# A change to a kernel

A Trainium2 kernel in Tile for eight cores. Each change is traced through the code before it is run; then its result is given, and at the end why.

## The inputs

From the reference program:

~~~python
kernel_name = 'mk_macaron_d1_jaxref_r8_2b5938'
~~~

The reference program's inputs, by name, type and shape, before any split over the cores:

~~~text
L0_attn_x: bfloat16 [8, 1024, 128]
L0_attn_Wq: bfloat16 [128, 128]
L0_attn_bq: bfloat16 [128]
L0_attn_Wk: bfloat16 [128, 128]
L0_attn_bk: bfloat16 [128]
L0_attn_Wv: bfloat16 [128, 128]
L0_attn_bv: bfloat16 [128]
L0_attn_Wo: bfloat16 [128, 128]
L0_attn_bo: bfloat16 [128]
L0_ffn_W_in: bfloat16 [128, 128]
L0_ffn_in_norm_w: bfloat16 [128]
L0_ffn_Wr: bfloat16 [8, 128]
L0_ffn_expert_bias: bfloat16 [8]
L0_ffn_Wg: bfloat16 [8, 512, 128]
L0_ffn_Wu: bfloat16 [8, 512, 128]
L0_ffn_Wd: bfloat16 [8, 128, 512]
L0_ffn_enorm_w: bfloat16 [8, 128]
L0_ffn_out_norm_w: bfloat16 [128]
L0_ffn_W_out: bfloat16 [128, 128]
~~~

## The kernel

This version passes the check below. Parts that the changes do not touch are left out, as marked.

~~~python
import einops
import numpy as np
import concourse.bass as bass
from concourse import mybir
from concourse.dve_ops import TENSOR_TENSOR_REDUCE
from concourse.kernels.custom_comms.mesh import tile_mesh_allgather_device
BF = mybir.dt.bfloat16
F16 = mybir.dt.float16
F32 = mybir.dt.float32
U16 = mybir.dt.uint16
U32 = mybir.dt.uint32
I32 = mybir.dt.int32
AF = mybir.ActivationFunctionType
ALU = mybir.AluOpType
AX = mybir.AxisListType
ET = mybir.EngineType
T = 4
N = T * 128
NCH = 8 // T
HN = 516 if T == 4 else 258
HC = HN // 16 + 1
NREG = 4
BIAS = {(0, 7): -30000.0} | {(1, i): 20000.0 for i in range(7)}
YD = range(8)
U = 2 * T
C = (2 * N + 128) // 16
RND = 1.5 * 2.0 ** 27
EPS = 1.1920928955078125e-07
def input_shard_spec():
    return {"L0_attn_x": (("core_a", "core_b", "hbm"), None, None)}
class _T:
    def __init__(self, shape, dtype, tag, bufs, space, parent=None):
        self.shape, self.dtype, self.tag, self.bufs, self.space, self.parent = shape, dtype, tag, bufs, space, parent
        self.real = None
        self.accs, self.users = [], []
    def __getitem__(self, key):
        n = int(np.prod(self.shape[1:]))
        return _V(self, [], np.broadcast_to(np.arange(n, dtype=np.int16).reshape([1] + list(self.shape[1:])), self.shape))[key]
class _DS:
    def __init__(self, hold, i, n):
        self.hold, self.i, self.n = hold, i, n
class _V:
    def __init__(self, tile, ops, dummy, est=None, deps=()):
        self.tile, self.ops, self.dummy, self.est, self.deps = tile, ops, dummy, est, tuple(deps)
    @property
    def shape(self):
        return self.dummy.shape
    def _n(self, op, dummy, est=None, deps=()):
        return _V(self.tile, self.ops + [op], dummy, est or self.est, self.deps + tuple(deps))
    def __getitem__(self, key):
        ks = key if isinstance(key, tuple) else (key,)
        deps = [k.hold for k in ks if isinstance(k, _DS)]
        dk = tuple(slice(0, k.n) if isinstance(k, _DS) else k for k in ks)
        return self._n(("get", ks), self.dummy[dk], deps=deps)
    def rearrange(self, pat, **kw):
        return self._n(("rearrange", pat, kw), einops.rearrange(self.dummy, pat, **kw))
    def unsqueeze(self, i):
        return self._n(("unsqueeze", i), np.expand_dims(self.dummy, i))
    def broadcast_to(self, shape):
        return self._n(("broadcast_to", shape), np.broadcast_to(self.dummy, shape))
    def shape_from_register(self, reg):
        return self._n(("shape", reg), self.dummy, est=36 * T, deps=[reg.hold])
    @property
    def mask(self):
        if self.dummy is None or self.deps:
            return -1
        m = np.zeros(int(np.prod(self.tile.shape[1:])), np.uint8)
        m[self.dummy[0].ravel()] = 1
        return int.from_bytes(np.packbits(m).tobytes(), "big")
    @property
    def n(self):
        return self.est or int(np.prod(self.dummy.shape[1:]))
class _Hold(_T):
    def __init__(self):
        super().__init__([1, 1], None, "hold", 1, None)
        self.val = None
class _Reg:
    def __init__(self, eng, i, hold):
        self.eng, self.i, self.hold = eng, i, hold
class _Op:
    pass
class _Eng:
    def __init__(self, rec, name):
        self._rec, self._name = rec, name
    def __getattr__(self, meth):
        def call(*a, **k):
            outs = [k[n] for n in ("out", "accum_out") if isinstance(k.get(n), _V)]
            dram_out = "out" in k and not outs
            if "out" not in k:
                outs.append(a[0])
            oid = {id(o) for o in outs}
            ins = [v for v in list(a) + list(k.values()) if isinstance(v, _V) and id(v) not in oid]
            rec = self._rec
            eng = getattr(rec.nc, self._name)
            def fn():
                with rec.nc.allow_low_precision(reason="sums of one slot number and zeros"):
                    getattr(eng, meth)(*[rec.res(v) for v in a], **{n: rec.res(v) for n, v in k.items()})
            dur, lat = rec.cost(self._name, meth, outs, ins, a, k)
            rec.add(self._name, dur, lat, fn, ins, outs, k.get("func") or (a[2] if meth == "activation" else None), dma=meth.startswith("dma_start"))
        return call
class _Rec:
    def __init__(self, tc, sb, ps):
        self.tc, self.nc, self.pools = tc, tc.nc, {"sb": sb, "ps": ps}
        self.ops = []
        self.grp = None
        self.chain, self.stage, self.reserve, self.lastdma, self.bias = 0, 0, 0, {}, BIAS
        for e in ("vector", "scalar", "tensor", "gpsimd", "sync"):
            setattr(self, e, _Eng(self, e))
    def res(self, v):
        if isinstance(v, _V):
            ap = self.real(v.tile)
            for op in v.ops:
                if op[0] == "get":
                    key = tuple(bass.ds(k.hold.val[k.i], k.n) if isinstance(k, _DS) else k for k in op[1])
                    ap = ap[key if len(key) > 1 else key[0]]
                elif op[0] == "rearrange":
                    ap = ap.rearrange(op[1], **op[2])
                elif op[0] == "shape":
                    ap = ap.shape_from_register(getattr(self.nc, op[1].eng).shape_register(op[1].i))
                else:
                    ap = getattr(ap, op[0])(op[1])
            return ap
        return v
    def real(self, t):
        if t.parent is not None:
            p, a, b = t.parent
            return self.real(p)[:, a:b]
        if t.real is None:
            t.real = self.pools[t.space].tile(t.shape, t.dtype, name=t.tag, bufs=t.bufs)
        return t.real
    def cost(self, eng, meth, outs, ins, a, k):
        n = outs[0].n if outs else 0
        psum = any(v.tile.space == "ps" for v in list(ins) + outs)
        if eng == "tensor":
            f32 = any(v.tile.dtype == F32 for v in ins) and meth == "matmul"
            return max(27, n * (0.43 if outs[0].est else 0.84)) * (4 if f32 else 1), 185
        if eng == "vector":
            ni = max([n] + [v.n for v in ins])
            bf = all(v.tile.dtype in (BF, F16) for v in list(ins) + outs)
            rate = 1.04
            if meth == "tensor_tensor" and bf and not psum:
                rate = 0.52
            if meth in ("tensor_scalar", "tensor_copy", "memset") and not psum:
                rate = 0.27 if bf else 0.52
            ptr = 60 if meth in ("tensor_scalar", "scalar_tensor_tensor") and any(v.n == 1 for v in ins) else 0
            return 67 + ni * rate + ptr, 130
        if eng == "scalar":
# ... lines 148 to 152 left out
            return c, 150
        if eng == "gpsimd":
            if meth == "indirect_copy":
                return 95 + 1.389 * ins[0].n, 80
# ... lines 157 to 162 left out
    def begin(self):
        self.grp = []
    def end(self):
        g, self.grp = self.grp, None
        fns = [x[3] for x in g]
        outs = [o for x in g for o in x[5]]
        ids = {id(o.tile) for o in outs}
        self.add(g[0][0], sum(x[1] for x in g), max(x[2] for x in g), lambda: [f() for f in fns], [v for x in g for v in x[4] if id(v.tile) not in ids], outs)
    def add(self, eng, dur, lat, fn, ins, outs, func=None, dma=False):
# ... lines 172 to 175 left out
        o.i, o.eng, o.dur, o.lat, o.fn, o.func = len(self.ops), eng, dur, lat, fn, func
        o.deps, o.tiles, o.soft = set(), [], []
        acc = []
        for v in list(ins) + [_V(d, [], None) for v in list(ins) + list(outs) for d in v.deps]:
            m = v.mask
            o.deps.update(i for i, k, w in v.tile.accs if w and k & m)
            acc.append((v.tile, (o.i, m, False)))
        for v in outs:
            m = v.mask
            o.deps.update(i for i, k, w in v.tile.accs if k & m or w and eng == "tensor" and v.tile.tag == "f")
            acc.append((v.tile, (o.i, m, True)))
        for t, e in acc:
            if e[2] and e[1] != 0:
                t.accs = [x for x in t.accs if x[1] & ~e[1] or x[0] == o.i]
            t.accs.append(e)
# ... lines 191 to 193 left out
        for t in o.tiles:
            while t.parent is not None:
                t = t.parent[0]
            if t not in roots and t.space is not None:
                roots.append(t)
                t.users.append(o.i)
# ... lines 200 to 206 left out
    def custom(self, eng, dur, lat, fn, ins, outs):
        self.add(eng, dur, lat, fn, ins, outs)
    def flush(self):
        ops = self.ops
# ... lines 211 to 222 left out
        ready = [0.0] * n
        cands = {e: [] for e in ("vector", "scalar", "tensor", "gpsimd", "sync")}
        free = {e: 0.0 for e in cands}
        tagfree = {}
# ... lines 227 to 249 left out
        while len(order) < n:
            best = None
            for e, cl in cands.items():
                eb = None
                for i in cl:
# ... lines 255 to 258 left out
                    pen = 0.0
                    if e == "scalar" and ops[i].func is not None:
                        need = "exp" if ops[i].func == AF.Exp else ("silu" if ops[i].func == AF.Silu else None)
                        if need and tset[0] and need != tset[0]:
                            pen = 1300.0
                    key = (s, pen - prio[i], i)
# ... lines 265 to 278 left out
            for t in o.roots:
                if id(t) not in alloc:
                    alloc.add(id(t))
                    fl = tagfree[t.tag]
                    fl.remove(min(fl))
            end = s + o.dur + (1300 if o.func in (AF.Exp, AF.Silu) and tset[0] not in (None, "exp" if o.func == AF.Exp else "silu") else 0)
            if o.func in (AF.Exp, AF.Silu):
                tset[0] = "exp" if o.func == AF.Exp else "silu"
            free[e] = end
            order.append((s, i))
            for t in o.roots:
                left[id(t)] -= 1
                if left[id(t)] == 0:
                    tagfree[t.tag].append(end + o.lat)
            for d, sl in succ[i]:
                ndep[d] -= 1
                lat = sl if sl is not None else o.lat if ops[d].eng != e or e == "vector" else 30
                ready[d] = max(ready[d], end + lat)
                if ndep[d] == 0:
# ... lines 298 to 300 left out
    def emit(self):
        ops, order = self.ops, self.order
        with self.tc.manual_schedule():
            for s, i in order:
                ops[i].fn()
def kernel(tc, ins, outs):
    x = ins["L0_attn_x"][0]
    from contextlib import ExitStack
    with ExitStack() as ctx:
# ... lines 310 to 312 left out
        def S(shape, dt, name, bufs=1):
            return _T(shape, dt, name, bufs, "sb")
        def FR(hf=0):
            return _T([128, 512], F32, "f", 7, "ps")
        def MM():
            return _T([128, 512], F32, "f", 7, "ps")
        def SM(hf):
            return smr[hf]
        small = _T([128, 512], F32, "small", 1, "ps")
        smr = [_T([128, 16 * T], F32, "smr", 1, "ps", (small, i * 16 * T, (i + 1) * 16 * T)) for i in range(NCH)]
        skv = [_T([128, 144], F32, "skv", 1, "ps", (small, 128 + i * 144, 272 + i * 144)) for i in range(2)]
        win = S([128, 128], BF, "win")
        nc.scalar.dma_start(out=win[:], in_=ins["L0_ffn_W_in"][:, :])
# ... lines 326 to 336 left out
        WT = S([128, 2, 8, 512], BF, "WT")
        WD = S([128, 4, 8, 128], BF, "WD")
# ... lines 339 to 349 left out
        idf = S([128, 128], F32, "idf")
        nc.gpsimd.memset(idf[:], 1.0)
        nc.gpsimd.affine_select(out=idf[:], in_=idf[:], compare_op=ALU.is_equal, fill=0.0, base=0, pattern=[[-1, 128]], channel_multiplier=1)
        idb = S([128, 128], BF, "idb")
        nc.vector.tensor_copy(idb[:], idf[:])
        rep8 = S([8, 8 * U], BF, "rep8")
        nc.vector.tensor_copy(rep8[:].rearrange("p (a b) -> p a b", b=8), idb[0:8, 0:8].unsqueeze(1).broadcast_to([8, U, 8]))
        su = S([128, 128], BF, "su")
        nc.gpsimd.memset(su[:], 1.0)
        nc.gpsimd.affine_select(out=su[:], in_=su[:], compare_op=ALU.is_gt, fill=0.0, base=0, pattern=[[1, 128]], channel_multiplier=-1)
        ones = S([128, 128], BF, "ones")
        nc.vector.memset(ones[:], 1.0)
# ... lines 362 to 366 left out
        nc.vector.memset(nhalf[:], -0.5)
        def itile(n, name, pattern, cmul=0, base=0, P=128, dt=F32):
            t_ = S([P, n], I32, name + "i")
            nc.gpsimd.iota(t_[:], pattern=pattern, base=base, channel_multiplier=cmul)
            f = S([P, n], dt, name)
            nc.vector.tensor_copy(f[:], t_[:])
            return f
# ... lines 374 to 377 left out
        iorep = S([128, C, U], F16, "iorep")
        nc.vector.tensor_copy(iorep[:], ioc[:].unsqueeze(2).broadcast_to([128, C, U]))
        tokid = itile(U, "tokid", [[128, T], [0, 2]], cmul=1, dt=F16)
        pcol = itile(1, "pcol", [[0, 1]], cmul=1)
        pint = S([128, 1], I32, "pint")
        nc.gpsimd.iota(pint[:], pattern=[[0, 1]], base=0, channel_multiplier=1)
        def pmask(bits, name):
            ti = S([128, 1], I32, name + "i")
            nc.vector.tensor_scalar(ti[:], pint[:], bits, None, op0=ALU.bitwise_and)
            tf = S([128, 1], F32, name)
            nc.vector.tensor_copy(tf[:], ti[:])
            return tf
# ... lines 390 to 399 left out
        en8 = S([8, 128], BF, "en8")
        nc.gpsimd.dma_start(out=en8[:], in_=ins["L0_ffn_enorm_w"][:, :])
        colsc = S([128, 3], BF, "colsc")
        for i, n in enumerate(("L0_ffn_out_norm_w", "L0_attn_bq", "L0_attn_bk")):
            nc.gpsimd.dma_start(out=colsc[:, i:i + 1], in_=ins[n].rearrange("(p o) -> p o", o=1))
        bvc = S([128, 1], BF, "bvc")
        nc.gpsimd.dma_start(out=bvc[:], in_=ins["L0_attn_bv"].rearrange("(p o) -> p o", o=1))
        bor = S([1, 128], BF, "bor")
        nc.gpsimd.dma_start(out=bor[:], in_=ins["L0_attn_bo"].rearrange("(o d) -> o d", o=1))
        inwt = S([128, 1], F32, "inwt")
        nc.vector.tensor_copy(inwt[:], colsb[:, 0:1])
# ... lines 411 to 415 left out
        nc.vector.tensor_reduce(rm[:], win[:], axis=AX.X, op=ALU.add)
        nc.vector.tensor_scalar(rm[:], rm[:], 1.0 / 128, None, op0=ALU.mult)
        nc.vector.tensor_scalar(wc[:], win[:], rm[:, 0:1], None, op0=ALU.subtract)
        pt = FR()
        nc.tensor.transpose(pt[:, 0:128], wc[:], idf[:])
        WcT = S([128, 137], BF, "WcT")
        nc.scalar.copy(WcT[:, 0:128], pt[:, 0:128])
        WcF = S([128, 137], F32, "WcF")
        nc.scalar.copy(WcF[:, 0:128], pt[:, 0:128])
        nc.gpsimd.memset(WcT[:, 136:137], 1.0 / 128)
        nc.gpsimd.memset(WcF[:, 136:137], 1.0 / 128)
        pt = FR()
        nc.tensor.matmul(pt[:, 0:8], wr[:], idb[0:8, 0:8], start=True, stop=True)
        wrT = S([128, 8], F32, "wrT")
        nc.vector.tensor_scalar(wrT[:], pt[:, 0:8], inw, None, op0=ALU.mult)
        pt = FR()
        nc.tensor.matmul(pt[:, 0:8], wc[:], wrT[:], start=True, stop=True)
        nc.vector.tensor_copy(WcF[:, 128:136], pt[:, 0:8])
        nc.vector.tensor_copy(WcT[:, 128:136], pt[:, 0:8])
# ... lines 435 to 449 left out
        def rsq(out, in_):
            nc.gpsimd.tensor_tensor(out, in_, nhalf[:, 0:in_.shape[-1]], op=ALU.pow)
        def stats(xt, hf):
            st = S([128, T, 6], F32, "st" + "abcd"[hf], 1)
            mv = S([128, T, 2], F32, "mv" + "abcd"[hf], 1)
            for t in range(T):
                nc.vector.bn_stats(st[:, t, :], xt[hf][:, t, :])
                nc.vector.bn_aggr(mv[:, t, :], st[:, t, :])
            return mv
        ctxs, holds = {}, {}
        def front(k, xin):
# ... lines 461 to 473 left out
            else:
                px = FR(hf)
                for t in range(T):
                    nc.tensor.transpose(px[:, t * 128:(t + 1) * 128], xin[hf][:, t, :], idf[:])
                xTb_t = S([128, N], F32, "xTf" + "abcd"[hf], 1)
                nc.scalar.copy(xTb_t[:], px[:, 0:N])
                xTb = xTb_t[:]
            pus = [FR(hf) for _ in range(T // 2)]
            pu = [pus[t // 2][:, 137 * (t % 2):137 * (t % 2) + 137] for t in range(T)]
            pv = [p[:, 0:274].rearrange("p (t c) -> p t c", t=2) for p in pus]
            for t in range(T):
                xs = xTb[:, t, :] if first else xTb[:, t * 128:(t + 1) * 128]
                nc.begin()
                nc.tensor.matmul(pu[t], xs, WcT[:] if first else WcF[:], start=True, stop=not first)
                if first:
                    nc.tensor.matmul(pu[t][:, 128:136], xs, wlo[:], start=False, stop=True)
                nc.end()
            m2 = S([128, T], F32, "m2" + "abcd"[hf], 1)
# ... lines 492 to 497 left out
            if first:
                nc.vector.tensor_scalar(va[:], mv[:, :, 1], EPS, EPS * 1e-5, op0=ALU.mult, op1=ALU.add)
            else:
                for i in range(T // 2):
                    nc.scalar.activation(m2[:, 2 * i:2 * i + 2], pv[i][:, :, 136], AF.Square, scale=EPS ** 0.5)
                nc.vector.tensor_scalar(va[:], ss[:], EPS / 128, EPS * 1e-5, op0=ALU.mult, op1=ALU.add)
                nc.vector.tensor_tensor(va[:], va[:], m2[:], op=ALU.subtract)
            nc.vector.scalar_tensor_tensor(va[:], ms[:], 1.0 / 128, va[:], op0=ALU.mult, op1=ALU.add)
            r = S([128, T], F32, "r" + "abcd"[hf], 1)
            rsq(r[:], va[:])
            rl = S([128, 2, T, 8], F32, "rl" + "abcd"[hf], 1)
            l = rl[:, 1]
            for i in range(T // 2):
                nc.vector.tensor_tensor(rl[:, 1, 2 * i:2 * i + 2], pv[i][:, :, 128:136], r[:, 2 * i:2 * i + 2].unsqueeze(2).broadcast_to([128, 2, 8]), op=ALU.mult)
            lb = S([128, T, 8], F32, "lb" + "abcd"[hf], 1)
            nc.vector.tensor_tensor(lb[:], l, eb[:].unsqueeze(1).broadcast_to([128, T, 8]), op=ALU.add)
            mx = S([128, T, 8], F32, "mx" + "abcd"[hf], 1)
            mi = S([128, T, 8], U16, "mi" + "abcd"[hf], 1)
# ... lines 516 to 518 left out
            mk = S([128, T, 2, 8], F32, "mk" + "abcd"[hf], 1)
            nc.vector.tensor_tensor(mk[:], mi[:, :, 0:2].unsqueeze(3).broadcast_to([128, T, 2, 8]), io8[:].unsqueeze(1).unsqueeze(1).broadcast_to([128, T, 2, 8]), op=ALU.is_equal)
            M = S([128, T, 8], BF, "M" + "abcd"[hf], 1)
            nc.vector.tensor_tensor(M[:], mk[:, :, 0, :], mk[:, :, 1, :], op=ALU.add)
            yield
            hb = S([128, T, 128], BF, "hb" + "abcd"[hf], 1)
            for t in range(T):
                nc.scalar.activation(hb[:, t, :], pu[t][:, 0:128], AF.Copy, scale=r[:, t:t + 1])
            ph = FR(hf)
            for t in range(T):
                nc.tensor.matmul(ph[:, t * 128:(t + 1) * 128], hb[:, t, :], idb[:], start=True, stop=True)
            hT = S([128, N], BF, "hT" + "abcd"[hf], 1)
            nc.scalar.activation(hT[:], ph[:, 0:N], AF.Copy, scale=inw)
            yield
            pr = FR(hf)
            rk = pr[:, 0:8 * T]
            nc.tensor.matmul(rk, su[:], M[:].rearrange("p t e -> p (t e)"), start=True, stop=False)
            for t in range(T - 1):
                n = T - 1 - t
                nc.tensor.matmul(pr[:, (t + 1) * 8:8 * T].rearrange("p (t e) -> p t e", e=8), ones[:], M[:, t:t + 1, :].broadcast_to([128, n, 8]), start=False, stop=(t == T - 2))
            lt = S([128, T, 2, 8], BF, "lt" + "abcd"[hf], 1)
            nc.vector.tensor_tensor(lt[:], io8[:].unsqueeze(1).unsqueeze(1).broadcast_to([128, T, 2, 8]), mi[:, :, 0:2].unsqueeze(3).broadcast_to([128, T, 2, 8]), op=ALU.is_gt)
            for t in range(T):
                for c in range(2):
# ... lines 543 to 547 left out
            nc.vector.tensor_scalar(b0[:], pr[:, 8 * T:8 * T + 8], -7.5, RND, op0=ALU.add, op1=ALU.add)
            base = S([128, 8], F32, "base" + "abcd"[hf], 1)
            nc.vector.scalar_tensor_tensor(base[:], b0[:], -RND, eoff[:], op0=ALU.add, op1=ALU.add)
            bi = S([1, 8], I32, "bi" + "abcd"[hf], 1)
            nc.vector.tensor_scalar(bi[:], base[0:1, :], 1.0 / 16, None, op0=ALU.mult)
            cnt = S([1, 8], I32, "cnt" + "abcd"[hf], 1)
            nc.vector.tensor_scalar(cnt[:], pr[0:1, 8 * T + 8:8 * T + 16], 1.0, None, op0=ALU.max)
            nc.vector.tensor_tensor(rl[:, 0], rk.rearrange("p (t e) -> p t e", t=T), base[:].unsqueeze(1).broadcast_to([128, T, 8]), op=ALU.add)
            pd_ = S([128, 2, T, 2, 8], F32, "pd_" + "abcd"[hf], 1)
            for v in (1, 0):
                nc.vector.tensor_tensor(pd_[:, v], mk[:], rl[:, v].unsqueeze(2).broadcast_to([128, T, 2, 8]), op=ALU.mult)
            sli = S([128, U], I32, "sli" + "abcd"[hf], 1)
            lsl = S([128, U], F32, "lsl" + "abcd"[hf], 1)
# ... lines 561 to 567 left out
            ohq = S([128, 16, U], F16, "ohq" + "abcd"[hf], 1)
            nc.vector.tensor_tensor(ohq[:], q16[:].unsqueeze(1).broadcast_to([128, 16, U]), io16[:].unsqueeze(2).broadcast_to([128, 16, U]), op=ALU.is_equal)
            nc.vector.tensor_tensor(ohq[:], ohq[:], tokid[:].unsqueeze(1).broadcast_to([128, 16, U]), op=ALU.mult)
            ohr = S([128, 128, U], F16, "ohr" + "abcd"[hf], 1)
            nc.vector.tensor_copy(ohr[:].rearrange("p (r m) u -> p r (m u)", r=8), ohq[:].rearrange("p m u -> p (m u)").unsqueeze(1).broadcast_to([128, 8, 16 * U]))
            ohc = S([128, C, U], F16, "ohc" + "abcd"[hf], 1)
            nc.vector.tensor_tensor(ohc[:], iorep[:], c16[:].unsqueeze(1).broadcast_to([128, C, U]), op=ALU.is_equal)
            yield
            pi = FR(hf)
            for u in range(U):
                nc.tensor.matmul(pi[:, 0:C], ohr[:, :, u], ohc[:, :, u], start=(u == 0), stop=(u == U - 1))
# ... lines 579 to 582 left out
                def ld(et=et, en=en):
                    eng = getattr(nc.nc, en)
                    _, v = nc.nc.values_load_multi_w_load_instructions(nc.res(cnt[0:1, 0:8]), engines=[et], min_val=1, max_val=N, skip_runtime_bounds_check_because="counts of 512 tokens, clamped from below")
                    for e0 in (0, 4):
                        eng.move_shape([eng.shape_register(sr0 + e0 + i) for i in range(4)], [[(1, v[e0 + i]), (1, 1), (1, 1), (1, 1)] for i in range(4)])
                nc.custom(en, 600, 0, ld, [cnt[:], idx[:]] if en == "vector" else [cnt[:]], [regs[en][:]])
            bv = _Hold()
            def ldb():
                _, bv.val = nc.nc.values_load_multi_w_load_instructions(nc.res(bi[0:1, 0:8]), engines=[ET.Pool], min_val=0, max_val=C, skip_runtime_bounds_check_because="prefix counts of 1024 choices, in sixteens")
            nc.custom("gpsimd", 600, 0, ldb, [bi[:]], [bv[:]])
            bvd = _Hold()
            def ldbd():
                _, bvd.val = nc.nc.values_load_multi_w_load_instructions(nc.res(bi[0:1, 0:8]), engines=[ET.DVE], min_val=0, max_val=C, skip_runtime_bounds_check_because="prefix counts of 1024 choices, in sixteens")
            nc.custom("vector", 600, 0, ldbd, [bi[:], idx[:]], [bvd[:]])
            yield
            R = S([128, 2, T, 8], F32, "R" + "abcd"[hf], 1)
            nc.vector.tensor_tensor(R[:], sli[:].rearrange("p (t c) -> p c t", c=2).unsqueeze(3).broadcast_to([128, 2, T, 8]), mskg[:].unsqueeze(1).unsqueeze(1).broadcast_to([128, 2, T, 8]), op=ALU.mult)
            pk = SM(hf)
            nc.tensor.matmul(pk[:, 0:16 * T], A32[:], R[:].rearrange("p c t g -> p (c t g)"), start=True, stop=True)
            cidx = cidxs[par]
            nc.vector.tensor_copy(cidx[:, 0:16 * T], pk[:, 0:16 * T])
            dl = S([128, T], F32, "dl" + "abcd"[hf], 1)
            slc = lsl[:].rearrange("p (t c) -> p t c", c=2)
            nc.vector.tensor_tensor(dl[:], slc[:, :, 0], slc[:, :, 1], op=ALU.subtract)
            th = S([128, T], F32, "th" + "abcd"[hf], 1)
            nc.scalar.activation(th[:], dl[:], AF.Tanh, scale=0.5)
            gt = S([128, T, 2], F32, "gt" + "abcd"[hf], 1)
            nc.vector.tensor_scalar(gt[:, :, 0], th[:], 0.5, 0.5, op0=ALU.mult, op1=ALU.add)
            nc.vector.tensor_scalar(gt[:, :, 1], th[:], -0.5, 0.5, op0=ALU.mult, op1=ALU.add)
            ctxs[k] = dict(regs=regs, idx=idx, cidx=cidx, hT=hT, mk=mk, gt=gt, bv=bv, bvd=bvd)
        def experts(k):
            hf = k % NCH
            sr0 = 8 * (k % NREG)
            bv, bvd, idx, hT, regs = (ctxs[k][n] for n in ("bv", "bvd", "idx", "hT", "regs"))
            yT = S([128, C + N // 16, 16], BF, "yT" + "abcd"[hf], 1)
            prev = None
            def down(e, al):
                pr_, ar_ = (_Reg(n, sr0 + e, regs[n]) for n in ("tensor", "scalar"))
                py = MM()
                for c in range(4):
                    nc.tensor.matmul(py[:, 0:N].shape_from_register(pr_), WD[:, c, e, :], al[c][:].shape_from_register(pr_), start=(c == 0), stop=(c == 3))
                stg = yst[hf][e % 2]
                nc.scalar.activation(stg[:].shape_from_register(ar_), py[:, 0:N].shape_from_register(ar_), AF.Copy)
                eng, b = (nc.vector, bvd) if e in YD else (nc.gpsimd, bv)
                eng.tensor_copy(yT[:, _DS(b, e, N // 16), :], stg[:].rearrange("p (a b) -> p a b", b=16))
            for e in range(8):
                hs = S([128, HN], BF, "hs" + "abcd"[hf], 3)
                nc.gpsimd.indirect_copy(hs[:, 0:HN], hT[:], idx[:, _DS(bv, e, HC)], i_know_this_is_slow=True)
                pr_, ar_, vr_ = (_Reg(n, sr0 + e, regs[n]) for n in ("tensor", "scalar", "vector"))
                al = []
                for c in range(4):
                    pgu = (MM()[:, 0:N], MM()[:, 0:N])
                    if T == 2:
                        pb = MM()
                        pgu = (pb[:, 0:N], pb[:, N:2 * N])
                    g = S([128, N], BF, "g" + "abcd"[hf], 4)
                    a = S([128, N], BF, "a" + "abcd"[hf], 8)
                    nc.reserve = 1
                    for j in range(2):
                        nc.tensor.matmul(pgu[j].shape_from_register(pr_), WT[:, j, e, c * 128:(c + 1) * 128], hs[:, 0:N].shape_from_register(pr_), start=True, stop=True)
                        if j == 1 and T == 2:
                            nc.scalar.activation(g[:].shape_from_register(ar_), pgu[0].shape_from_register(ar_), AF.Silu)
                        elif j == 0 and T == 4:
                            nc.scalar.activation(g[:].shape_from_register(ar_), pgu[0].shape_from_register(ar_), AF.Silu)
                        elif j == 1:
                            nc.ops[-1].soft.append((nc.ops[-2].i, -100.0))
                    nc.reserve = 0
                    nc.vector.custom_op(TENSOR_TENSOR_REDUCE, out=a[:].shape_from_register(vr_), in0=g[:].shape_from_register(vr_), in1=pgu[1].shape_from_register(vr_), s0=0.0, s1=1.0)
                    al.append(a)
                if prev is not None:
                    down(*prev)
                prev = (e, al)
                yield
            down(*prev)
            ctxs[k]["yT"] = yT
        def combine(k, xin, xout):
            hf = k % NCH
            T0 = hf * T
            yT, cidx, mk, gt = (ctxs[k][n] for n in ("yT", "cidx", "mk", "gt"))
            pm = SM(hf)
            if T == 2:
                gb = S([128, 516], BF, "gy" + "abcd"[hf], 1)
                nc.gpsimd.indirect_copy(gb[:], yT[:, 0:C, :].rearrange("p a b -> p (a b)"), cidx[:, 0:33], i_know_this_is_slow=True)
                gv = [gb[:, 0:N], gb[:, N:2 * N]]
                sqb = S([128, 512], BF, "sq" + "abcd"[hf], 1)
                nc.scalar.activation(sqb[:], gb[:, 0:512], AF.Square)
                qv = [sqb[:, 0:N], sqb[:, N:2 * N]]
            else:
                gv, qv = [], []
                for c in range(2):
                    g_ = S([128, 516], BF, "gy" + "abcd"[hf], 2)
                    nc.gpsimd.indirect_copy(g_[:], yT[:, 0:C, :].rearrange("p a b -> p (a b)"), cidx[:, c * 32:c * 32 + 33], i_know_this_is_slow=True)
                    gv.append(g_[:, 0:N])
                    sq = S([128, N], BF, "sq" + "abcd"[hf], 2)
                    nc.scalar.activation(sq[:], g_[:, 0:N], AF.Square)
                    qv.append(sq[:])
            for c in range(2):
                for t in range(T):
                    nc.tensor.matmul(pm[:, t * 2 + c:t * 2 + c + 1], qv[c][:, t * 128:(t + 1) * 128], mean1[:], start=True, stop=True)
            yield
            mse = S([128, U], F32, "mse" + "abcd"[hf], 1)
            nc.vector.tensor_scalar(mse[:], pm[:, 0:U], EPS, None, op0=ALU.add)
            rs = S([128, U], F32, "rs" + "abcd"[hf], 1)
            rsq(rs[:], mse[:])
            nc.vector.tensor_tensor(rs[:], rs[:], gt[:].rearrange("p t c -> p (t c)"), op=ALU.mult)
            wm = S([128, 8 * U], BF, "wm" + "abcd"[hf], 1)
            nc.vector.tensor_tensor(wm[:].rearrange("p (u e) -> p u e", e=8), mk[:].rearrange("p t c e -> p (t c) e"), rs[:].unsqueeze(2).broadcast_to([128, U, 8]), op=ALU.mult)
            pw = FR(hf)
            nc.tensor.matmul(pw[0:8 * U, 0:128], wm[:], idb[:], start=True, stop=True)
            wmT = S([8 * U, 128], BF, "wmT" + "abcd"[hf], 1)
            nc.scalar.copy(wmT[:], pw[0:8 * U, 0:128])
            yield
            oc = []
            for c in range(2):
                pe = FR(hf)
                for t in range(T):
                    nc.tensor.matmul(pe[:, t * 128:(t + 1) * 128], EN[:, t * 2 + c, :], wmT[:], start=True, stop=True)
                o_ = S([128, N], BF, "oc" + "abcd"[hf], 2)
                nc.vector.tensor_tensor(o_[:], pe[:, 0:N], gv[c], op=ALU.mult)
                oc.append(o_)
            yield
            oT = S([128, N], BF, "oT" + "abcd"[hf], 1)
            nc.vector.tensor_tensor(oT[:], oc[0][:], oc[1][:], op=ALU.add)
            sqo = S([128, N], BF, "sqo" + "abcd"[hf], 1)
            nc.scalar.activation(sqo[:], oT[:], AF.Square)
            pm = SM(hf)
            po = FR(hf)
            for t in range(T):
                sl = slice(t * 128, (t + 1) * 128)
                nc.tensor.matmul(pm[:, t:t + 1], sqo[:, sl], mean1[:], start=True, stop=True)
                nc.tensor.matmul(po[:, sl], oT[:, sl], woT[:], start=True, stop=True)
            yield
            mso = S([128, T], F32, "mso" + "abcd"[hf], 1)
            nc.vector.tensor_scalar(mso[:], pm[:, 0:T], EPS, None, op0=ALU.add)
            ro = S([128, T], F32, "ro" + "abcd"[hf], 1)
            rsq(ro[:], mso[:])
            for t in range(T):
                nc.vector.scalar_tensor_tensor(xout[hf][:, t, :], po[:, t * 128:(t + 1) * 128], ro[:, t:t + 1], xin[hf][:, t, :], op0=ALU.mult, op1=ALU.add)
        Ssb = [S([128, 144], BF, f"Ssb{i}") for i in range(7)]
        def attn(hf):
            T0 = hf * T
            mv = stats(x1, hf)
            va = S([128, T], F32, "va" + "abcd"[hf], 1)
            nc.vector.tensor_scalar(va[:], mv[:, :, 1], 1e-5, None, op0=ALU.add)
            rl_ = S([128, T], F32, "rln" + "abcd"[hf], 1)
            rsq(rl_[:], va[:])
            xn = S([128, T, 128], BF, "xn" + "abcd"[hf], 1)
            nb = S([128, T], F32, "nb" + "abcd"[hf], 1)
            nc.vector.scalar_tensor_tensor(nb[:], mv[:, :, 0], -1.0, rl_[:], op0=ALU.mult, op1=ALU.mult)
            for t in range(T):
                if t % 2 == 0:
                    nc.vector.tensor_scalar(xn[:, t, :], x1[hf][:, t, :], mv[:, t, 0:1], rl_[:, t:t + 1], op0=ALU.subtract, op1=ALU.mult)
                else:
                    nc.scalar.activation(xn[:, t, :], x1[hf][:, t, :], AF.Identity, scale=rl_[:, t:t + 1], bias=nb[:, t:t + 1])
            pt = FR(hf)
            for t in range(T):
                nc.tensor.matmul(pt[:, 0:N].rearrange("p (q t) -> p t q", t=T)[:, t, :], xn[:, t, :], idb[:], start=True, stop=True)
            xnT = S([128, N], BF, "xnT" + "abcd"[hf], 1)
            nc.scalar.copy(xnT[:], pt[:, 0:N])
            yield
            qk = []
            for i, nm in ((1, "qT"), (2, "kT")):
                pq = FR(hf)
                nc.tensor.matmul(pq[:, 0:N], wsm[i][:], xnT[:], start=True, stop=True)
                bias = cols[:, i + 1:i + 2]
                ex = S([128, N], BF, "ex" + "abcd"[hf], 2)
                nc.scalar.activation(ex[:], pq[:, 0:N], AF.Exp, bias=bias)
                rl = S([128, N], BF, "rlu" + "abcd"[hf], 2)
                nc.scalar.activation(rl[:], pq[:, 0:N], AF.Relu, bias=bias)
                o_ = S([128, N], BF, nm + "abcd"[hf], 1)
                nc.vector.scalar_tensor_tensor(o_[:], ex[:], 1.0, rl[:], op0=ALU.min, op1=ALU.add)
                qk.append(o_)
            yield
            qT, kT = qk
            qx = S([128, 4, N], BF, "qx" + "abcd"[hf], 1)
            for j in range(4):
                (nc.gpsimd if j == 3 else nc.vector).tensor_scalar(qx[:, j, :], qT[:], hm[:, j:j + 1], None, op0=ALU.mult)
            pt = FR(hf)
            for t in range(T):
                nc.tensor.matmul(pt[:, t * 128:(t + 1) * 128], kT[:, t * 128:(t + 1) * 128], idb[:], start=True, stop=True)
            kt = S([128, N], BF, "kt" + "abcd"[hf], 1)
            nc.scalar.copy(kt[:], pt[:, 0:N])
            yield
            pv = FR(hf)
            for t in range(T):
                nc.tensor.matmul(pv[:, t * 128:(t + 1) * 128], xnT[:, t * 128:(t + 1) * 128], wsm[3][:], start=True, stop=True)
            v9 = S([128, T, 16, 9], BF, "v9" + "abcd"[hf], 1)
            nc.vector.memset(v9[:, :, :, 8:9], 1.0)
            nc.scalar.copy(v9[:, :, :, 0:8], pv[:, 0:N].rearrange("p (t h d) -> p t h d", t=T, h=16))
            oa = S([128, T, 128], BF, "oa" + "abcd"[hf], 1)
            for t in range(T):
                i = T0 + t
                sl = slice(t * 128, (t + 1) * 128)
                yield
                AS = [S([128, 512], BF, f"AS{G}" + "abcd"[hf], 3) for G in range(4)]
                for G in range(4):
                    p = FR(hf)
                    nc.tensor.matmul(p[:].rearrange("p (j q) -> p j q", j=4), kT[32 * G:32 * G + 32, sl], qx[32 * G:32 * G + 32, :, sl], start=True, stop=True, tile_position=(32 * G, 0))
                    if G % 2 == 0:
                        nc.vector.tensor_tensor(AS[G][:].rearrange("p (j q) -> p j q", j=4), p[:].rearrange("p (j q) -> p j q", j=4), cm[:].unsqueeze(1).broadcast_to([128, 4, 128]), op=ALU.mult)
                    else:
                        nc.scalar.copy(AS[G][:], p[:])
                        nc.gpsimd.affine_select(out=AS[G][:].rearrange("p (j q) -> p j q", j=4), in_=AS[G][:].rearrange("p (j q) -> p j q", j=4), compare_op=ALU.is_ge, fill=0.0, base=0, pattern=[[0, 4], [1, 128]], channel_multiplier=-1)
                pn = FR(hf)
                v9f = v9[:, t].rearrange("p h c -> p (h c)")
                yield
                nc.begin()
                for j in range(i):
                    nc.tensor.matmul(pn[:, 0:144], qT[:, sl], Ssb[j][:], start=(j == 0), stop=True, skip_group_check=True)
                for h in range(16):
                    nc.tensor.matmul(pn[:, h * 9:h * 9 + 9], AS[h // 4][:, (h % 4) * 128:(h % 4 + 1) * 128], v9[:, t, h, :], start=(i == 0), stop=True, skip_group_check=True)
                nc.end()
                if i < 7:
                    Sps = skv[i % 2][:]
                    nc.tensor.matmul(Sps, kt[:, sl], v9f, start=True, stop=True)
                    nc.vector.tensor_tensor(Ssb[i][:], Sps, bd[:], op=ALU.mult)
                pn3 = pn[:, 0:144].rearrange("p (h c) -> p h c", c=9)
                rd = S([128, 16], F32, "rd" + "abcd"[hf], 2)
                nc.vector.reciprocal(rd[:], pn3[:, :, 8])
                nc.vector.tensor_tensor(oa[:, t, :].rearrange("p (h d) -> p h d", d=8), pn3[:, :, 0:8], rd[:].unsqueeze(2).broadcast_to([128, 16, 8]), op=ALU.mult)
            pt = FR(hf)
            for t in range(T):
                nc.tensor.matmul(pt[:, t * 128:(t + 1) * 128], oa[:, t, :], idb[:], start=True, stop=True)
            yield
            oaT = S([128, N], BF, "oaT" + "abcd"[hf], 1)
            nc.scalar.copy(oaT[:], pt[:, 0:N])
            po = FR(hf)
            for t in range(T):
                sl = slice(t * 128, (t + 1) * 128)
                nc.tensor.matmul(po[:, sl], oaT[:].rearrange("p (q t) -> p t q", t=T)[:, t, :], wsm[4][:], start=True, stop=False)
                nc.tensor.matmul(po[:, sl], ones[0:1, :], bof[:], start=False, stop=True)
            nc.vector.tensor_tensor(x2[hf][:], po[:, 0:N].rearrange("p (t d) -> p t d", t=T), x1[hf][:], op=ALU.add)
        def merge(*gens):
            gens = [[c, g, 0] for c, g in gens]
            while gens:
                for x in list(gens):
                    try:
                        nc.chain, nc.stage = x[0], x[2]
                        v = next(x[1])
                        if v is not None:
                            x[2] = v
                    except StopIteration:
                        gens.remove(x)
            nc.chain = nc.stage = 0
        def chain(*gens):
            for g in gens:
                yield from g()
        merge(*[(i + 1, front(i, xbh)) for i in range(NCH)])
        nc.stage = 7
        cm = S([128, 128], F32, "cm")
        nc.gpsimd.memset(cm[:], 1.0)
        nc.gpsimd.affine_select(out=cm[:], in_=cm[:], compare_op=ALU.is_ge, fill=0.0, base=0, pattern=[[1, 128]], channel_multiplier=-1)
        p8 = pmask(7, "p8")
        pd8 = S([128, 1], F32, "pd8")
        nc.vector.tensor_tensor(pd8[:], pcol[:], p8[:], op=ALU.subtract)
        io16x8 = itile(144, "io16x8", [[8, 16], [0, 9]])
        bd = S([128, 144], F32, "bd")
        nc.vector.tensor_scalar(bd[:], io16x8[:], pd8[:, 0:1], None, op0=ALU.is_equal)
        hm32 = pmask(24, "hm32")
        io4x8 = itile(4, "io4x8", [[8, 4]])
        hm = S([128, 4], F32, "hm")
        nc.vector.tensor_scalar(hm[:], io4x8[:], hm32[:, 0:1], None, op0=ALU.is_equal)
        en_m = S([8 * U, U], BF, "en_m")
        io8x8 = itile(U, "io8x8", [[8, U]], P=8 * U)
        nc.vector.tensor_scalar(en_m[:], io8x8[:], pd8[0:8 * U, 0:1], None, op0=ALU.is_equal)
        pt = FR()
        nc.tensor.matmul(pt[0:8 * U, 0:128], rep8[:], en8[:], start=True, stop=True)
        nc.scalar.copy(en64[:], pt[0:8 * U, 0:128])
        EN = S([8 * U, U, 128], BF, "EN")
        nc.gpsimd.tensor_tensor(EN[:], en_m[:].unsqueeze(2).broadcast_to([8 * U, U, 128]), en64[:].unsqueeze(1).broadcast_to([8 * U, U, 128]), op=ALU.mult)
        cols = S([128, 4], F32, "cols")
        nc.vector.tensor_copy(cols[:, 1:4], colsc[:])
        woT = S([128, 128], BF, "woT")
        nc.vector.tensor_scalar(woT[:], wsm[0][:], cols[:, 1:2], 0.5, op0=ALU.mult, op1=ALU.mult)
        pt = FR()
        nc.tensor.matmul(pt[0:1, 0:128], bvc[:], wsm[4][:], start=True, stop=True)
        bof = S([1, 128], BF, "bof")
        nc.vector.tensor_tensor(bof[:], pt[0:1, 0:128], bor[:], op=ALU.add)
        done = [0]
        def whole(i):
            yield 1
            yield from experts(i)
            yield 2
            yield from combine(i, xbh, x1)
            while done[0] < i:
                yield
            yield 3
            yield from attn(i)
            done[0] = i + 1
            yield 4
            yield from front(NCH + i, x2)
            yield 5
            yield from experts(NCH + i)
            yield 6
            yield from combine(NCH + i, x2, x3)
        merge(*[(i + 1, whole(i)) for i in range(NCH)])
        for hf in range(NCH):
            every = S([128, 8, N], BF, "every", 2)
            ov = outs[0][:, hf * N:(hf + 1) * N, :].rearrange("r (p t) d -> p r (t d)", t=T)
            def gather(every=every, hf=hf):
                tile_mesh_allgather_device(tc, nc.real(every)[:], nc.real(x3[hf])[:].rearrange("p t d -> p (t d)"), "R P F -> S P R F", replica_groups=[list(range(8))])
            nc.custom("gpsimd", 1500, 6000, gather, [x3[hf][:]], [every[:]])
            nc.sync.dma_start(out=ov, in_=every[:])
        nc.flush()
        nc.emit()
~~~

## The check

Each version is built for the chip and then run in the instruction-level simulator with its race detector on. The run must end, and the outputs must be finite and agree with the reference within bounds. A version can fail by a data race, a semaphore race, a deadlock, NaN or inf, wrong values, a read of memory that it has not written, or a refusal by the build. The simulator fills memory that was never written with NaN and refuses most reads of bytes that still belong to an earlier tile. Tile gives a tile its slot at its first write; tiles of one tag take their slots in the order in which the code first writes them, while other ready work may be reordered; a deadlock over slots is found when the kernel is built.

## Change 1, to the kernel above

~~~diff
--- before.py
+++ after.py
@@ -718,7 +718,7 @@
             rsq(ro[:], mso[:])
             for t in range(T):
                 nc.vector.scalar_tensor_tensor(xout[hf][:, t, :], po[:, t * 128:(t + 1) * 128], ro[:, t:t + 1], xin[hf][:, t, :], op0=ALU.mult, op1=ALU.add)
-        Ssb = [S([128, 144], BF, f"Ssb{i}") for i in range(7)]
+        Ssb = [S([128, 2, 144], BF, f"Ssb{i}") for i in range(8)]
         def attn(hf):
             T0 = hf * T
             mv = stats(x1, hf)
@@ -756,7 +756,7 @@
             qT, kT = qk
             qx = S([128, 4, N], BF, "qx" + "abcd"[hf], 1)
             for j in range(4):
-                (nc.gpsimd if j == 3 else nc.vector).tensor_scalar(qx[:, j, :], qT[:], hm[:, j:j + 1], None, op0=ALU.mult)
+                nc.vector.tensor_scalar(qx[:, j, :], qT[:], hm[:, j:j + 1], None, op0=ALU.mult)
             pt = FR(hf)
             for t in range(T):
                 nc.tensor.matmul(pt[:, t * 128:(t + 1) * 128], kT[:, t * 128:(t + 1) * 128], idb[:], start=True, stop=True)
@@ -774,28 +774,37 @@
                 i = T0 + t
                 sl = slice(t * 128, (t + 1) * 128)
                 yield
-                AS = [S([128, 512], BF, f"AS{G}" + "abcd"[hf], 3) for G in range(4)]
-                for G in range(4):
+                ab = [slice(t * 128 + 64 * c, t * 128 + 64 * c + 64) for c in range(2)]
+                hp = [slice(0, 64), slice(64, 128)]
+                AS = [S([128, 512], BF, f"AS{g}" + "abcd"[hf], 3) for g in range(2)]
+                for g in range(2):
                     p = FR(hf)
-                    nc.tensor.matmul(p[:].rearrange("p (j q) -> p j q", j=4), kT[32 * G:32 * G + 32, sl], qx[32 * G:32 * G + 32, :, sl], start=True, stop=True, tile_position=(32 * G, 0))
-                    if G % 2 == 0:
-                        nc.vector.tensor_tensor(AS[G][:].rearrange("p (j q) -> p j q", j=4), p[:].rearrange("p (j q) -> p j q", j=4), cm[:].unsqueeze(1).broadcast_to([128, 4, 128]), op=ALU.mult)
+                    for G in (2 * g, 2 * g + 1):
+                        for c in range(2):
+                            nc.tensor.matmul(p[hp[c], 256 * (G % 2):256 * (G % 2) + 256].rearrange("p (j q) -> p j q", j=4), kT[32 * G:32 * G + 32, ab[c]], qx[32 * G:32 * G + 32, :, ab[c]], start=True, stop=True, tile_position=(32 * G, 64 * c))
+                    a3 = AS[g][:].rearrange("p (j q) -> p j q", j=8)
+                    if g == 0:
+                        nc.vector.tensor_tensor(a3, p[:].rearrange("p (j q) -> p j q", j=8), cm[:].unsqueeze(1).broadcast_to([128, 8, 64]), op=ALU.mult)
                     else:
-                        nc.scalar.copy(AS[G][:], p[:])
-                        nc.gpsimd.affine_select(out=AS[G][:].rearrange("p (j q) -> p j q", j=4), in_=AS[G][:].rearrange("p (j q) -> p j q", j=4), compare_op=ALU.is_ge, fill=0.0, base=0, pattern=[[0, 4], [1, 128]], channel_multiplier=-1)
+                        nc.scalar.copy(AS[g][:], p[:])
+                        for c in range(2):
+                            nc.gpsimd.affine_select(out=a3[hp[c]], in_=a3[hp[c]], compare_op=ALU.is_ge, fill=0.0, base=0, pattern=[[0, 8], [1, 64]], channel_multiplier=-1)
                 pn = FR(hf)
                 v9f = v9[:, t].rearrange("p h c -> p (h c)")
                 yield
+                nc.tensor.matmul(pn[:, 144:288], kt[0:64, sl], v9f[0:64], start=True, stop=True)
+                n = 2 if i < 7 else 1
+                if n == 2:
+                    nc.tensor.matmul(pn[:, 288:432], kt[:, sl], v9f, start=True, stop=True)
+                nc.vector.tensor_tensor(Ssb[i][:, 0:n], pn[:, 144:144 + 144 * n].rearrange("p (n c) -> p n c", n=n), bd[:].unsqueeze(1).broadcast_to([128, n, 144]), op=ALU.mult)
                 nc.begin()
                 for j in range(i):
-                    nc.tensor.matmul(pn[:, 0:144], qT[:, sl], Ssb[j][:], start=(j == 0), stop=True, skip_group_check=True)
-                for h in range(16):
-                    nc.tensor.matmul(pn[:, h * 9:h * 9 + 9], AS[h // 4][:, (h % 4) * 128:(h % 4 + 1) * 128], v9[:, t, h, :], start=(i == 0), stop=True, skip_group_check=True)
+                    nc.tensor.matmul(pn[:, 0:144], qT[:, sl], Ssb[j][:, 1], start=(j == 0), stop=True, skip_group_check=True)
+                nc.tensor.matmul(pn[64:128, 0:144], qT[:, ab[1]], Ssb[i][:, 0], start=(i == 0), stop=True, skip_group_check=True, tile_position=(0, 64))
+                for c in range(2):
+                    for h in range(16):
+                        nc.tensor.matmul(pn[hp[c], h * 9:h * 9 + 9], AS[h // 8][hp[c], (h % 8) * 64:(h % 8 + 1) * 64], v9[hp[c], t, h, :], start=(i == 0 and c == 0), stop=True, skip_group_check=True, tile_position=(64 * c, 64 * c))
                 nc.end()
-                if i < 7:
-                    Sps = skv[i % 2][:]
-                    nc.tensor.matmul(Sps, kt[:, sl], v9f, start=True, stop=True)
-                    nc.vector.tensor_tensor(Ssb[i][:], Sps, bd[:], op=ALU.mult)
                 pn3 = pn[:, 0:144].rearrange("p (h c) -> p h c", c=9)
                 rd = S([128, 16], F32, "rd" + "abcd"[hf], 2)
                 nc.vector.reciprocal(rd[:], pn3[:, :, 8])
@@ -829,9 +838,10 @@
                 yield from g()
         merge(*[(i + 1, front(i, xbh)) for i in range(NCH)])
         nc.stage = 7
-        cm = S([128, 128], F32, "cm")
+        cm = S([128, 64], F32, "cm")
         nc.gpsimd.memset(cm[:], 1.0)
-        nc.gpsimd.affine_select(out=cm[:], in_=cm[:], compare_op=ALU.is_ge, fill=0.0, base=0, pattern=[[1, 128]], channel_multiplier=-1)
+        for c in range(2):
+            nc.gpsimd.affine_select(out=cm[64 * c:64 * c + 64], in_=cm[64 * c:64 * c + 64], compare_op=ALU.is_ge, fill=0.0, base=0, pattern=[[1, 64]], channel_multiplier=-1)
         p8 = pmask(7, "p8")
         pd8 = S([128, 1], F32, "pd8")
         nc.vector.tensor_tensor(pd8[:], pcol[:], p8[:], op=ALU.subtract)
~~~

### Trace

1. The diff, hunk by hunk.
   - `Ssb`: seven tiles `[128,144]` become eight tiles `[128,2,144]`, BF.
   - `qx`: the j=3 multiply moves from gpsimd to vector.
   - Block body: slices `ab` and `hp` are added. `AS` goes from four tags to two per half. Scores go into two PSUM tiles `p`, each shared by two values of G. The mask is cut to 64 columns.
   - States: these move from `skv` into columns 144:432 of `pn`. `pn` columns 0:144 are built from full states, one half state and 64-token local products.
   - `cm`: becomes `[128,64]`, with one `affine_select` per 64 partitions.

2. `Ssb` bytes and writers. Each tile grows from 288 to 576 bytes and one is added, while two `AS` tags times three buffers of 1024 bytes go per half, so SBUF shrinks. `Ssb[i][:, 0:n]` is written with n=2 for i=0..6 and n=1 for i=7. Reads are `Ssb[j][:, 1]` for j<i≤7, so j≤6, and `Ssb[i][:, 0]`. The unwritten `Ssb[7][:, 1]` is never read. Half 1 reads j=0..3 from half 0, and `while done[0] < i: yield` records those writers first.

3. `qx` on vector: BF input, `[128,1]` F32 scalar and BF output, all in SBUF from partition 0. This is legal, and the same values result.

4. Is the split causal sum right? Columns of `xnT` are q*T+t through the rearrange in `pt`, so `sl` is 128 consecutive tokens and `ab[c]` is 64 of them. For i=0, queries 0..63 get only local keys 0..63. Queries 64..127 get `Ssb[0][:, 0]`, made from `kt[0:64, sl]` and `v9f[0:64]`, plus local keys 64..127. For i=3, `Ssb[0..2][:, 1]` are added for all rows. For i=7, j runs 0..6. Every earlier key is counted once.

5. Head indexing. G=2g+(G%2), and head h=4G+j lands at column 256*(G%2)+64j, which is 64*(h%8) in `AS[h//8]`. For h=13: AS[1], G=3, column 256+64=320 and (13%8)*64=320. Keys sit on partitions `hp[c]`, as do the rows of `v9[hp[c], t, h, :]`, so both matmul operands start on the same partition, 0 or 64.

6. Is all of `p` written before `scalar.copy(AS[g][:], p[:])` reads it? Two G times 256 columns and two c times 64 partitions cover 128×512. It is. The four scores matmuls per `p` all have start=True. A later `first_mm` clears bits in its quadrants but leaves data, and nothing accumulates there.

7. `pn` flags. The two state matmuls start and stop at 144:288 and 288:432, so clearing bits does no harm to data already written. The vector multiply reads 144:432 while the group later writes 0:144 in the same bank. Could TensorE overlap that read? The group reads `Ssb[i][:, 0]`, which that very vector instruction writes, so it waits for the read to finish. For i=7 the read is 144:288 only, all written.

8. Accumulation at i=0: `pn[64:128, 0:144]` starts and sets bits in quadrants 2 and 3. The c=0 matmuls each start in quadrants 0 and 1, on disjoint nine-column ranges. The c=1 matmuls have start=False, and by the Trainium skill's PSUM page a zero region covers only the quadrants written, so the set bits survive and the products add. At i=3, j=0 starts all four quadrants over 0:144, and the rest add. The sum is right in both cases, and `pn3` reads fully written columns.

9. Mask: `pattern=[[0, 8], [1, 64]]`, multiplier -1, applied to `a3[hp[c]]`. If the channel count begins at the operand's own first partition, q−k≥0 is kept for each half, and `cm` is built likewise. The Trainium skill does not say how the count begins. Step 4 needs the relative reading, and a small doubt remains. Dependency masks ignore partitions, so the two calls are simply ordered.

10. Operand legality. `pn[64:128]` with `tile_position=(0, 64)` has K=128 and M=64. Position (64c, 64c) has K=M=64, and (32G, 64c) has K=32 and M=64. Row positions match the operands' start partitions and column positions match the output's, as the TensorE page asks. The state multiply has one PSUM input, `pn`, and `bd` in SBUF.

11. Row tiles and banks. Before, each G had its own `p = FR(hf)`, one bank per row tile. Now, for g=0, the issue order is (0,0), (0,64), (32,0), (32,64), all into one bank. The first and third both write partitions 0:64, that is quadrants 0 and 1, at columns 0:256 and 256:512. Row groups 0 and 1 hold different weights, so these matmuls may run concurrently in the array.

12. Does anything keep (0,0) and (32,0) apart? The recorder's rule `w and eng == "tensor" and v.tile.tag == "f"` only fixes their order on the TensorE queue. Tile likewise gives two TensorE instructions queue order alone. The Trainium skill's PSUM page states that different row tiles cannot access one bank at the same time, that software must synchronise them, and that two writes from different row tiles of one tiling mode into one bank × quadrant raise the collision error. Disjoint columns do not help. Between them in this `p` stands only (0,64), which itself runs in another column tile and can overlap. No semaphore wait on the first one's completion is written. For g=1 the same holds with rows 64 and 96. The suspicion stays open.

13. The same question in `pn`: (0,0) and (64,64) are different row tiles in one bank but write quadrants 0-1 and 2-3. Measured collisions are per bank × quadrant, so this pair is milder. Before c=1, the K=128 matmul at (0,64) uses every row group and so shares rows with what follows.

14. Removed lines: `skv` is left without users, and `small` is still written through `smr`. Slots: two `p` tiles and one `pn` per block replace four and one under the seven-slot tag, so demand falls. No new wait cycle shows in the printed lines, and flush is partly left out.

15. Weighing. Values, reads and space trace correctly. The fault met first is two row tiles writing one bank and the same quadrants of `p` with only queue order between them, on every block. Whether the race detector models TensorE against itself is not shown, so a pass remains possible. The masks' channel origin is the lesser risk. The forecast is a PSUM bank conflict.

Verdict before the run: it fails with a data race (chance of passing: 42 in 100).

### Result

The version failed with a data race.

~~~text
concourse.bass_interp.WorkerRaceCondition: Worker process crashed during simulation: 1 (exit code 1), 2 (exit code 1), 3 (exit code 1), 4 (exit code 1), 5 (exit code 1), 6 (exit code 1), 7 (exit code 1), 8 (exit code 1)
Worker 1 raised bass_rust.PsumBankConflict: PSUM bank conflict (core 0): PE WRITE(f_1588) and the earlier PE WRITE(f_1588) both use PSUM bank 0, partitions 0-31, and nothing orders them: the earlier instruction is PE instruction #652 and engine PE is only synchronized with PE instructions through #626. PSUM collision: two Tensor Engine matmuls from different row tiles (stationary operands at SBUF partitions 64 and 96, tiling mode 32x64) write the same PSUM bank quadrant (partitions 0-63 and 0-63) without ordering. The PE array runs different row tiles of one tiling mode concurrently; on trn2 t [cut]
Prior Instruction I-1589 :  PE Matmult wait:S[DVE_88]>=255 out=[dt.float32@f_1588_set:[[512, 64], [1, 256]]] in=[dt.bfloat16@qxa_1564_set+131072:[[2048, 32], [512, 4], [1, 64]], dt.bfloat16@kTa_1560_set+32768:[[512, 32], [1, 64]]] start_tensor_calc=True stop_tensor_calc=True tile_size=(32, 64) tile_position=(64, 0) ldweights=False  layer=timed_kernel
Current Instruction I-1606 :  PE Matmult out=[dt.float32@f_1588_set+256:[[512, 64], [1, 256]]] in=[dt.bfloat16@qxa_1564_set+196608:[[2048, 32], [512, 4], [1, 64]], dt.bfloat16@kTa_1560_set+49152:[[512, 32], [1, 64]]] start_tensor_calc=True stop_tensor_calc=True tile_size=(32, 64) tile_position=(96, 0) ldweights=False  layer=timed_kernel
Prior Instruction Traceback:
File "kernel.py", line 897, in kernel
nc.emit()
File "kernel.py", line 305, in emit
ops[i].fn()
File "kernel.py", line 97, in fn
getattr(eng, meth)(*[rec.res(v) for v in a], **{n: rec.res(v) for n, v in k.items()})
Current Instructi
~~~

## Trying a fix

Step 12 found it, with g=1's rows 64 and 96: I-1589 and I-1606 write `f_1588`, bank 0, partitions 0-63; the earlier is PE #652, and PE is synchronized only through #626. The message is cut afterwards. Each G needs its own `p`.

~~~diff
--- before.py
+++ after.py
@@ -779,13 +779,15 @@
                 AS = [S([128, 512], BF, f"AS{g}" + "abcd"[hf], 3) for g in range(2)]
                 for g in range(2):
-                    p = FR(hf)
+                    a3 = AS[g][:].rearrange("p (j q) -> p j q", j=8)
                     for G in (2 * g, 2 * g + 1):
+                        p = FR(hf)
                         for c in range(2):
-                            nc.tensor.matmul(p[hp[c], 256 * (G % 2):256 * (G % 2) + 256].rearrange("p (j q) -> p j q", j=4), kT[32 * G:32 * G + 32, ab[c]], qx[32 * G:32 * G + 32, :, ab[c]], start=True, stop=True, tile_position=(32 * G, 64 * c))
-                    a3 = AS[g][:].rearrange("p (j q) -> p j q", j=8)
-                    if g == 0:
-                        nc.vector.tensor_tensor(a3, p[:].rearrange("p (j q) -> p j q", j=8), cm[:].unsqueeze(1).broadcast_to([128, 8, 64]), op=ALU.mult)
-                    else:
-                        nc.scalar.copy(AS[g][:], p[:])
+                            nc.tensor.matmul(p[hp[c], 0:256].rearrange("p (j q) -> p j q", j=4), kT[32 * G:32 * G + 32, ab[c]], qx[32 * G:32 * G + 32, :, ab[c]], start=True, stop=True, tile_position=(32 * G, 64 * c))
+                        ah = AS[g][:, 256 * (G % 2):256 * (G % 2) + 256]
+                        if g == 0:
+                            nc.vector.tensor_tensor(ah.rearrange("p (j q) -> p j q", j=4), p[:, 0:256].rearrange("p (j q) -> p j q", j=4), cm[:].unsqueeze(1).broadcast_to([128, 4, 64]), op=ALU.mult)
+                        else:
+                            nc.scalar.copy(ah, p[:, 0:256])
+                    if g == 1:
                         for c in range(2):
                             nc.gpsimd.affine_select(out=a3[hp[c]], in_=a3[hp[c]], compare_op=ALU.is_ge, fill=0.0, base=0, pattern=[[0, 8], [1, 64]], channel_multiplier=-1)
~~~

Every scores bank now receives one row tile, and its next owner waits for the copy out. The `AS` columns are unchanged. In `pn` the two row tiles write different quadrants. Score tiles per block return to four, as in the passing kernel, but `pn` now takes its slot before `AS` is needed, so slot order is some risk. The half-partition `affine_select` origin and the `pn` flags may still hide a fault. A pass is more likely than not. Chance of passing: 77 in 100.

The patched version passed the check.

The patched version passed, not run on a chip. The patch cures the fault: each `p` has one row tile. It gives up the two shared score tiles per block and their joint copy-outs; the 64-token blocks and the states in `pn` stay. "Each G needs its own `p`" is too strong, as a real wait between the two row tiles would also do. No other printed place needs mending.

## Why change 1 failed

The rule is in the message and on the Trainium skill's PSUM page: different row tiles of one tiling mode run concurrently and must not write one bank × quadrant without ordering. Before the change, one `p` per G protected these lines.

Real hardware can report this too: for two such writes the skill page measured error 1004 at four or more fp32 columns per matmul, and here there are 256.

The trace in hindsight. The forecast was right, and steps 11 and 12 decided it.

Step 7 is false in part: "The group reads `Ssb[i][:, 0]`, which that very vector instruction writes, so it waits". For i>0 the first group matmuls read `Ssb[j][:, 1]` with j<i and write `pn[:, 0:144]` before `Ssb[i]` is read. What separates them from the vector read is Tile's ordering of two engines on one bank.

The doubts of step 9 (mask origin) and step 13 (`pn` at (64c, 64c), other quadrants) are settled in the simulator: the patched version keeps both and passes. Step 15's doubt about TensorE against itself is settled: the detector models it. Step 14 leaned on the partly unseen flush, and its count of two `p` tiles per block holds for the failing version; the patched version is back at four and still found its slots.

To carry over. When small matmuls are packed into one PSUM tile, list for each bank and 32-partition quadrant the row positions that write it; two different row positions of one tiling mode need a real ordering between them, since TensorE queue order and disjoint columns are not enough.
